# A change to a kernel

A Trainium2 kernel in raw Bass. Each change is traced through the code before it is run; then its result is given, and at the end why.

## The inputs

From the reference program:

~~~python
kernel_name = 'mk_seq_postln_d1_jaxref_r8_4d5402'
~~~

The reference program's inputs, by name, type and shape:

~~~text
L0_attn_x: float32 [16, 512, 128]
L0_attn_Win: float32 [772, 128]
L0_attn_conv_w: float32 [512, 4]
L0_attn_conv_b: float32 [512]
L0_attn_dt_bias: float32 [4]
L0_attn_A_log: float32 [4]
L0_attn_D: float32 [4]
L0_attn_norm_w: float32 [256]
L0_attn_Wout: float32 [128, 256]
L0_ffn_centroids: float32 [8, 128]
L0_ffn_W1: float32 [8, 128, 512]
L0_ffn_b1: float32 [8, 512]
L0_ffn_W2: float32 [8, 512, 128]
L0_ffn_b2: float32 [8, 128]
~~~

## The kernel

This version passes the check below. Parts that the changes do not touch are left out, as marked.

~~~python
from contextlib import ExitStack
import concourse.bass as bass
from concourse import mybir
from concourse.alu_op_type import AluOpType as ALU
F32 = mybir.dt.float32
BF16 = mybir.dt.bfloat16
I32 = mybir.dt.int32
U32 = mybir.dt.uint32
ACT = mybir.ActivationFunctionType
AX_X = mybir.AxisListType.X
P = 128
SEQS, TOKS = 16, 512
NC = TOKS // P
H, HD = 4, 64
DI = H * HD
CC = DI // P
XC = CC + 2
TAPS = 4
# ... lines 19 to 24 stand in the diff
REGION = TOKENS + P
# ... lines 26 to 30 left out
SEGS = 2 * E
assert FULL <= 2 * TOKS * EARLY // P - (E - 1)
assert COVER >= 2 * TOKS * EARLY // P + (E - 1) and COVER % 8 == 0
SPARE = E * REGION
LOG_TERMS = (13, 11, 9, 7, 5, 3)
# ... lines 36 to 38 left out
G0 = 2
Q = 32
KS = 3 * Q
NH = NC * H
POS_STEPS = 1
PLACE_STEPS = 5
# ... lines 45 to 49 left out
class Seq:
    def __init__(self, half, off):
        self.half, self.off = half, off
        self.n = 2 * half + off
        self.par = off % 2
        self.use = half + off // 2
    def plus(self, d):
        return Seq(self.half, self.off + d)
def wait(eng, sem, value):
    if not isinstance(value, int) or value > 0:
        eng.wait_ge(sem, value)
def build(nc, t, out):
    ctx = ExitStack()
    with ctx:
        def sb(name, shape, dt=F32):
            return ctx.enter_context(nc.sbuf_tensor(name, shape, dt))
        def bank(name):
            return ctx.enter_context(nc.psum_tensor(name, [P, 512], F32))
        def sem(name):
            return ctx.enter_context(nc.semaphore(name))
        sorted_rows = nc.dram_tensor("sorted_rows", [SPARE + E * P, ROW], F32, kind="Internal").ap()
        tile_list = nc.dram_tensor("tile_list", [TILES, 2], I32, kind="Internal").ap()
# ... lines 72 to 80 stand in the diff
        norm_w = sb("norm_w_sb", [P, CC])
        dt_bias = sb("dt_bias_sb", [P, H])
# ... lines 83 to 85 left out
        b1 = sb("b1_sb", [P, E * FB])
        b2 = sb("b2_sb", [P, E, P])
        ident = sb("ident", [P, P])
        upto = sb("upto", [P, P])
        after = sb("after", [P, P])
        before_b = sb("before_b", [P, P], BF16)
        ones = sb("ones", [P, P])
# ... lines 93 to 98 left out
        seg_row = sb("seg_row", [P, SEGS + 1])
        token_id = sb("token_id", [P, 2, NC])
# ... lines 101 to 107 stand in the diff
        sz = [sb(f"sz{i}", [P, CC, TOKS]) for i in range(2)]
        xD = [sb(f"xD{i}", [P, CC, TOKS]) for i in range(2)]
        vals = sb("vals", [P, SEQS, 5, NC * H])
# ... lines 111 to 114 left out
        S = [sb(f"S{i}", [KS, P], BF16) for i in range(2)]
# ... lines 116 to 122 left out
        Gm = sb("Gm", [P, NC, P])
        M = [sb(f"M{i}", [P, H, P]) for i in range(2)]
        Xdt = [sb(f"Xdt{i}", [P, DI]) for i in range(2)]
# ... lines 126 to 132 left out
        gt = sb("gt", [P, CC, TOKS])
        ms = sb("ms", [P, NC])
        rms = sb("rms", [P, NC])
        st = sb("st", [P, NC, 6])
        mv = sb("mv", [P, NC, 2])
# ... lines 138 to 147 stand in the diff
        topi = sb("topi", [P, NC, 8], U32)
# ... lines 149 to 174 left out
        xs = [spare[:, i * ROW:(i + 1) * ROW] for i in range(RING)]
        w1e = [xT[:, i, :] for i in range(4)]
# ... lines 177 to 187 stand in the diff
        yy = [big[:, 2 * i:2 * i + 2, :].rearrange("p k (c d) -> p k c d", c=NC)
              for big in (acc, xc[0]) for i in range(2)]
# ... lines 190 to 204 left out
        pl = [bank(f"pl{i}") for i in range(2)]
        p4 = bank("p4")
        p5 = bank("p5")
        p6 = bank("p6")
# ... lines 209 to 212 left out
        w_in = sem("w_in")
# ... lines 214 to 234 stand in the diff
                     "u_ready", "gate_step", "chosen_ready", "ms_ready", "pos_step", "rank_read",
                     "rows_ready", "parts_ready", "split_step")
# ... lines 237 to 244 stand in the diff
        table_out = sem("table_out")
        table_in = sem("table_in")
# ... lines 247 to 254 left out
        (sT_psum, w1e_ready, h_psum, hT_ready, ye_psum, ye_ready) = [sem(n) for n in names_b]
        fin_out = [sem(f"fin_out{i}") for i in range(FIN)]
# ... lines 257 to 264 stand in the diff
            if not isinstance(value, int):
# ... lines 266 to 269 left out
        x_seq = t["x"].rearrange("b (c p) d -> b p c d", p=P)
        out_seq = out.rearrange("b (p c) d -> b p c d", p=P)
        moe_seq = moe_rows.rearrange("(k b p c) d -> b p k c d", k=2, b=SEQS, p=P)
        def tokens(ap, n=H):
# ... lines 274 to 279 stand in the diff
            return isinstance(s.n, int) and s.n > SEQS - 1 - k
# ... lines 281 to 294 left out
        def _(dq):
            for k in range(2):
                dq.dma_start(land[k], x_seq[k]).then_inc(seq_in[k], 16)
            for dst, name in ((w_xbc[:, :], "w_xbc"), (dt_bias[:, :], "dt_bias"), (conv_w[:, :, :], "conv_w")):
# ... lines 299 to 305 stand in the diff
            def slot_dma(s, scan, project, route):
# ... lines 307 to 313 stand in the diff
            dq.dma_start(w1[:, :, :], t["w1"]).then_inc(moe_w_in, 16)
            dq.dma_start(w2[:, :, :, :], t["w2"]).then_inc(moe_w_in, 16)
# ... lines 316 to 383 left out
        def _(pe):
# ... lines 385 to 413 left out
            def enter_x(q):
                pe.wait_ge(seq_in[q], 16)
                wait(pe, xT_ready, q - 1)
                for c in range(NC):
                    mm = pe.transpose((p5, p7)[q % 2][:, c * P:(c + 1) * P], land[q][:, c, :], ident[:, :])
# ... lines 419 to 434 stand in the diff
                q = Seq(0, 0)
                pe.wait_ge(pool_const, 2)
# ... lines 437 to 442 stand in the diff
                project_block(q, 1)
                enter_x(2)
                for k in range(3, SEQS):
# ... lines 446 to 451 left out
                        project_block(q, 2)
# ... lines 453 to 458 stand in the diff
                        pe.wait_ge(picks_made, 1)
# ... lines 460 to 463 left out
                enter_dt(SEQS - 1)
# ... lines 465 to 470 stand in the diff
                for c in range(NC):
                    tok = slice(c * P, (c + 1) * P)
# ... lines 473 to 494 stand in the diff
                for k in range(1, NC):
                    mm = pe.matmul(p4[:, (k + 1) * E:(NC + 1) * E], ones_b[:, :], picked[:, 0:(NC - k) * E],
                                   start=False, stop=True, skip_group_check=True)
                mm.then_inc(rank_psum, 1)
# ... lines 499 to 519 left out
            def slot_pe(s, scan, project, route):
# ... lines 521 to 524 left out
                for c in range(NC):
                    tok = slice(c * P, (c + 1) * P)
                    n = NC * s.n + c
# ... lines 528 to 544 stand in the diff
                                      start=True, stop=True).then_inc(off_psum, 1)
                    if project:
                        project_block(q, c)
                    if project and c == 1:
                        if q.n == G0:
                            pe.wait_ge(parts_ready, 2)
# ... lines 551 to 557 stand in the diff
                        if c > 0:
# ... lines 559 to 564 left out
                        if c > 0:
                            pe.wait_ge(carried_ready, (NC - 1) * s.n + c)
                            for k in range(CC):
# ... lines 568 to 573 stand in the diff
                            if c == 0:
                                exponents(s, 2)
# ... lines 576 to 592 stand in the diff
                if scan:
                    pe.wait_ge(sq_done, NC * (s.n + 1))
                    pe.wait_ge(yv_ready, NC * (s.n + 1))
                    for c in range(NC):
                        for k in range(CC):
                            mm = pe.matmul(p7[:, c * PADN:(c + 1) * PADN], ysq[:, k, c * P:(c + 1) * P],
                                           ones[:, 0:PADN], start=(k == 0), stop=(k == CC - 1))
                    mm.then_inc(ss_psum, 1)
# ... lines 601 to 623 stand in the diff
            pe.wait_ge(state_ready, (NC - 1) * SEQS)
            pe.wait_ge(ms_ready, SEQS)
            up(0)
            transpose_rows(2)
# ... lines 628 to 651 stand in the diff
            def exp_exponents(n, c):
                act.wait_ge(diff_psum, n + 1)
# ... lines 654 to 657 left out
            def enter_dt(g, lo, hi):
                w = (hi - lo) * NC * H
                act.wait_ge(v_ready, g + 1)
                act.activation(ev[:, 0:w], v[:, 0:w], ACT.Abs).then_inc(abs_done, 1)
                act.wait_ge(abs_done, g + 1)
# ... lines 663 to 672 stand in the diff
                wait(act, decayed_ready, (NC - 2) * (q.n - 1))
                wait(act, carried_ready, (NC - 1) * (q.n - 1))
# ... lines 675 to 680 stand in the diff
                wait(act, diff_psum, NC * (q.n - 1))
                act.copy(S[q.par][:, :], o).then_inc(S_ready, 1)
# ... lines 683 to 700 left out
            def enter_all():
# ... lines 702 to 707 left out
                tap0(q, 1)
# ... lines 709 to 714 stand in the diff
                keep_parts(q, p6[0:KS, P:2 * P])
# ... lines 716 to 718 left out
                exp_exponents(0, 0)
# ... lines 720 to 729 stand in the diff
# ... lines 730 to 735 left out
            def normalise(r, k):
                if k == 0:
# ... lines 738 to 758 stand in the diff
                    enter_all()
                    return
                for c in range(NC):
                    n = NC * s.n + c
                    if scan and (c + 1 < NC or project):
# ... lines 764 to 769 stand in the diff
                        enter_dt(1, G0, SEQS)
# ... lines 771 to 779 left out
                    if project and c == 3:
# ... lines 781 to 788 stand in the diff
# ... lines 789 to 820 left out
            last = Seq(0, SEQS - 1)
            sent = (TILES - 3 - FIN_AT - 8) // FIN_TILES + 1
# ... lines 823 to 834 stand in the diff
# ... lines 835 to 844 left out
        def _(dve):
            def chain(s, base):
                count = [base]
                def link(ins, apart=False):
# ... lines 849 to 852 left out
                    else:
# ... lines 854 to 861 stand in the diff
            dve.memset(neg_half[:, :], -0.5).then_inc(const_ready, 1)
# ... lines 863 to 872 stand in the diff
                if j == 1:
                    dve.wait_ge(tap0_done, XC * q.n + k + 1)
# ... lines 875 to 880 left out
                if j < TAPS - 1:
                    ins.then_inc(tap_done, 1)
# ... lines 883 to 894 stand in the diff
                if k == 0:
                    dve.wait_ge(ev_ready, g + 1)
# ... lines 897 to 954 left out
            def residual(s):
                dve.wait_ge(out_psum, s.n + 1)
                dve.wait_ge(rms_ready, s.n + 1)
                dve.wait_ge(xres_in[s.par], 16 * (s.use + 1))
# ... lines 959 to 973 stand in the diff
                    ins = dve.bn_aggr(mv[:, k, :], st[:, k, :])
# ... lines 975 to 1021 left out
            def tiles_ahead(n, m):
                in_table(dve.tensor_tensor(q_ahead[:, 0:n, 0:m], ahead_of[:, 0:n, 0:m],
                                           q_tiles[:, 0:m].unsqueeze(1).broadcast_to([P, n, m]), ALU.mult))
                in_table(dve.tensor_reduce(ends[:, 0:n], q_ahead[:, 0:n, 0:m], AX_X, ALU.add))
            def row_steps(n):
                in_table(dve.tensor_tensor(steps[:, 0:n], jump[:, 1:n + 1], jump[:, 0:n], ALU.subtract))
                in_table(dve.tensor_scalar(steps[:, 0:n], steps[:, 0:n], 32.0, 1.0, ALU.mult, ALU.add))
# ... lines 1029 to 1053 left out
            def late_counts():
                count_rows(SEQS)
                count_tiles(tiles[:, :, :])
                in_table(dve.tensor_tensor(q_tiles[:, E:SEGS], tiles[:, 1, :], starts[:, 1, :], ALU.subtract))
            def late_jumps():
                first = starts[:, :, :].rearrange("p k e -> p (k e)")[:, 0:SEGS + 1]
                in_table(dve.tensor_tensor(jump[:, 1:SEGS + 2], first, ends[:, :], ALU.subtract))
                in_table(dve.scalar_tensor_tensor(out=jump[:, 1:SEGS + 2], in0=jump[:, 1:SEGS + 2],
                                                  scalar=float(P), in1=seg_row[:, :], op0=ALU.mult, op1=ALU.add))
# ... lines 1063 to 1082 left out
            def slot_dve(s, scan, project, route):
# ... lines 1084 to 1107 left out
                for c in range(NC):
                    n = NC * s.n + c
                    if project and c > 0:
                        tap(q, c - 1, 1)
# ... lines 1112 to 1118 stand in the diff
                    if scan and c > 0:
# ... lines 1120 to 1210 left out
            for j in range(TILES):
# ... lines 1212 to 1215 left out
                if j == 2:
# ... lines 1217 to 1244 stand in the diff
                    add_rows(n)
# ... lines 1246 to 1269 left out
        def _(pool):
# ... lines 1271 to 1328 left out
            def place_rows(r):
# ... lines 1330 to 1340 left out
                part = prow
# ... lines 1342 to 1351 stand in the diff
                link(pool.tensor_copy(slot[r.par][:, :, :], half[2][:, :, :, 0]))
                pool.tensor_scalar(token_id[:, :, :], token_id[:, :, :], 1.0, float(TOKS), ALU.mult,
                                   ALU.add).then_inc(slot_ready, 1)
            def scatter(q, c, k):
                if (c, k) == (0, 0):
                    wait_apart(pool, slot_ready, q.n + 1)
# ... lines 1358 to 1364 stand in the diff
                                   per_head(cur[s.par][:, 4, :], c), ALU.mult).then_inc(decayed_ready, 1)
            def decay_x(s, c):
                pool.wait_ge(Xdt_ready, NC * s.n + c + 1)
                wait(pool, state_psum, (NC - 1) * s.n + c - 1)
                pool.tensor_tensor(heads(Xdd[c % 2][:, :]), heads(Xdt[c % 2][:, :]),
                                   per_head(cur[s.par][:, 3, :], c), ALU.mult).then_inc(Xdd_ready, 1)
# ... lines 1371 to 1376 stand in the diff
                scatters = not (isinstance(s.n, int) and s.n < 2)
# ... lines 1378 to 1429 left out
            def root(n):
# ... lines 1431 to 1433 left out
                pool.tensor_tensor(fnb[n][:, :], fmv[n][:, :, 0], frs[n][:, :], ALU.mult).then_inc(fnb_ready, 1)
# ... lines 1435 to 1445 stand in the diff
                    add_experts(n)
# ... lines 1447 to 1466 left out
        w_z=arr(win[:, 0:DI]),
        w_xbc=arr(win[:, DI:DI + XC * P]),
        w_dt=arr(win[:, DI + XC * P:]),
        w_gate=arr(np.asarray(L0_ffn_centroids).T),
        w_out=arr(np.asarray(L0_attn_Wout).T.reshape(CC, P, P).transpose(1, 0, 2)),
        conv_w=arr(np.asarray(L0_attn_conv_w).reshape(XC, P, TAPS).transpose(1, 0, 2)),
        conv_b=arr(np.asarray(L0_attn_conv_b).reshape(XC, P).T),
        skip=arr(np.repeat(np.asarray(L0_attn_D), HD).reshape(CC, P).T),
        norm_w=arr(np.asarray(L0_attn_norm_w).reshape(CC, P).T),
        dt_bias=arr(np.broadcast_to(np.asarray(L0_attn_dt_bias), (P, H))),
        A_log=arr(np.broadcast_to(np.asarray(L0_attn_A_log), (P, H))),
        w1=arr(np.asarray(L0_ffn_W1).transpose(1, 0, 2)),
        b1=arr(np.asarray(L0_ffn_b1).reshape(E * FB, P).T),
# ... lines 1480 to 1489 left out
~~~

## The check

Each version is built for the chip and then run in the instruction-level simulator with its race detector on. The run must end, and the outputs must be finite and agree with the reference within bounds. A version can fail by a data race, a semaphore race, a deadlock, NaN or inf, wrong values, a read of memory that it has not written, or a refusal by the build. The simulator fills memory that was never written with NaN and refuses most reads of bytes that still belong to an earlier tile.

## Change 1, to the kernel above

~~~diff
--- before.py
+++ after.py
@@ -19,6 +19,9 @@
 E, FF = 8, 512
 FB = FF // P
 EPS = 1e-5
+DT = H + E
+OUTW = E + P
+G1 = 10
 PADN = 96
 TOKENS = SEQS * TOKS
 ROW = P + 2
@@ -72,9 +75,9 @@
         moe_rows = nc.dram_tensor("moe_rows", [2 * TOKENS, P], F32, kind="Internal").ap()
         w_z = sb("w_z", [P, DI])
         w_xbc = sb("w_xbc", [P, XC * P])
-        w_dt = sb("w_dt", [P, PADN])
-        w_gate = sb("w_gate", [P, PADN])
-        w_out = sb("w_out", [P, CC, P])
+        w_dt = sb("w_dt", [P, DT])
+        w_gate = sb("w_gate", [P, E])
+        w_out = sb("w_out", [P, CC, OUTW])
         conv_w = sb("conv_w_sb", [P, XC, TAPS])
         conv_b = sb("conv_b_sb", [P, XC])
         skip = sb("skip", [P, CC])
@@ -101,7 +104,8 @@
         region = sb("region", [P, E])
         next_row = sb("next_row", [P, E])
         pad_tile = sb("pad_tile", [P, ROW])
-        xres = [sb(f"xres{i}", [P, NC, P]) for i in range(2)]
+        xres = [sb(f"xres{i}", [P, NC, OUTW]) for i in range(2)]
+        x_logits = sb("x_logits", [P, SEQS, NC, E])
         xT = sb("xT", [P, SEQS, TOKS])
         acc = sb("acc", [P, XC, TOKS])
         xc = [sb(f"xc{i}", [P, XC, TOKS]) for i in range(2)]
@@ -138,10 +142,11 @@
         ve = sb("ve", [P, NC])
         rstd = sb("rstd", [P, NC])
         shift = sb("shift", [P, NC])
-        pair = [sb(f"pair{i}", [P, 2, NC, ROW]) for i in range(2)]
+        pair = [sb(f"pair{i}", [P, 2, NC, E + ROW]) for i in range(2)]
         rowA = [b[:, 0] for b in pair]
         rowB = [b[:, 1] for b in pair]
-        uT = sb("uT", [P, TOKS])
+        turned = sb("turned", [P, TOKS])
+        scaled = sb("scaled", [P, NC, E])
         eg = sb("eg", [P, NC, E])
         gates = sb("gates", [P, NC, E])
         top = sb("top", [P, NC, 8])
@@ -177,11 +182,11 @@
         hT = [xT[:, 4 + i, :].rearrange("p (f s) -> p f s", f=FB) for i in range(4)]
         sT = [xT[:, 8, i * P:(i + 1) * P] for i in range(4)]
         ye = [xT[:, 9 + i // 4, i % 4 * P:(i % 4 + 1) * P] for i in range(8)]
-        land = ([Gm[:, :, :], uT[:, :].rearrange("p (c d) -> p c d", c=NC)]
+        land = ([Gm[:, :, :], turned[:, :].rearrange("p (c d) -> p c d", c=NC)]
                 + [big[:, k, :].rearrange("p (c d) -> p c d", c=NC)
                    for big in (xc[1], sz[1], xD[1], ysq, gt) for k in range(2)]
                 + [xc[1][:, k, :].rearrange("p (c d) -> p c d", c=NC) for k in range(2, 4)]
-                + [rowB[0][:, :, 0:P], rowB[1][:, :, 0:P]])
+                + [rowB[0][:, :, E:OUTW], rowB[1][:, :, E:OUTW]])
         v, ev = (L[0][:, 2 * k:2 * k + 2, :].rearrange("p h s -> p (h s)") for k in range(2))
         sp = ([L[1][:, 2 * k:2 * k + 2, :].rearrange("p h s -> p (h s)") for k in range(2)]
               + [b2e_mem[:, 2 * k:2 * k + 2, :].rearrange("p k s -> p (k s)") for k in range(2)] + [tail[:, :]])
@@ -214,21 +219,25 @@
         w_early = sem("w_early")
         moe_w_in = sem("moe_w_in")
         a_log_in = sem("a_log_in")
-        padding_zero = sem("padding_zero")
+        gate_sum = sem("gate_sum")
+        w_dt_ready = sem("w_dt_ready")
+        gates_in = sem("gates_in")
+        fold_psum = sem("fold_psum")
+        folded = sem("folded")
         const_ready = sem("const_ready")
         const_step = sem("const_step")
         pool_const = sem("pool_const")
         seq_in = [sem(f"seq_in{i}") for i in range(SEQS)]
         xres_in = [sem(f"xres_in{i}") for i in range(2)]
         names_pe = ("xT_psum", "dt_psum", "proj_psum", "z_psum", "sums_psum", "diff_psum", "G_psum",
-                    "tr_psum", "off_psum", "y_psum", "state_psum", "ss_psum", "out_psum", "uT_psum",
-                    "logit_psum", "rank_psum", "S_psum")
-        (xT_psum, dt_psum, proj_psum, z_psum, sums_psum, diff_psum, G_psum, tr_psum, off_psum, y_psum,
-         state_psum, ss_psum, out_psum, uT_psum, logit_psum, rank_psum, S_psum) = [sem(n) for n in names_pe]
+                    "tr_psum", "B0_psum", "off_psum", "y_psum", "state_psum", "ss_psum", "out_psum",
+                    "rank_psum", "S_psum")
+        (xT_psum, dt_psum, proj_psum, z_psum, sums_psum, diff_psum, G_psum, tr_psum, B0_psum, off_psum, y_psum,
+         state_psum, ss_psum, out_psum, rank_psum, S_psum) = [sem(n) for n in names_pe]
         names_act = ("xT_ready", "abs_done", "ev_ready", "L_ready", "tap0_done", "Btok_ready", "sq_done", "cur_ready", "S_ready",
-                     "uT_ready", "rowB_ready", "eg_ready", "decays_ready", "xc_ready", "sz_ready",
+                     "rowB_ready", "eg_ready", "decays_ready", "xc_ready", "sz_ready",
                      "xD_ready")
-        (xT_ready, abs_done, ev_ready, L_ready, tap0_done, Btok_ready, sq_done, cur_ready, S_ready, uT_ready, rowB_ready,
+        (xT_ready, abs_done, ev_ready, L_ready, tap0_done, Btok_ready, sq_done, cur_ready, S_ready, rowB_ready,
          eg_ready, decays_ready, xc_ready, sz_ready, xD_ready) = [sem(n) for n in names_act]
         names_dve = ("x1_ready", "Gm_ready", "M_ready", "Xdt_ready", "v_ready", "yv_ready", "state_ready",
                      "sp_step", "a_ready", "tap_done", "conv_done", "carried_ready", "ln_step", "ve_ready", "shift_ready",
@@ -237,8 +246,8 @@
         (x1_ready, Gm_ready, M_ready, Xdt_ready, v_ready, yv_ready, state_ready, sp_step, a_ready,
          tap_done, conv_done, carried_ready, ln_step, ve_ready, shift_ready, u_ready, gate_step, chosen_ready,
          ms_ready, pos_step, rank_read, rows_ready, parts_ready, split_step) = [sem(n) for n in names_dve]
-        names_pool = ("slot_ready", "place_step", "picks_made", "Xdd_ready", "decayed_ready", "g_ready", "rms_ready", "rstd_ready")
-        (slot_ready, place_step, picks_made, Xdd_ready, decayed_ready, g_ready, rms_ready, rstd_ready) = [sem(n) for n in names_pool]
+        names_pool = ("slot_ready", "place_step", "picks_made", "Xdd_ready", "decayed_ready", "g_ready", "rms_ready", "rstd_ready", "scaled_ready")
+        (slot_ready, place_step, picks_made, Xdd_ready, decayed_ready, g_ready, rms_ready, rstd_ready, scaled_ready) = [sem(n) for n in names_pool]
         scattered = [[sem(f"scattered_{'AB'[k]}{i}") for k in range(2)] for i in range(2)]
         table_step = sem("table_step")
         found_ready = sem("found_ready")
@@ -257,8 +266,8 @@
         last_half = sem("last_half")
         (moe_sum, fin_step, fve_ready, frs_ready, fnb_ready, fout_ready) = [
             sem(n) for n in ("moe_sum", "fin_step", "fve_ready", "frs_ready", "fnb_ready", "fout_ready")]
-        W_EARLY = 5
-        W_LOADS = 6
+        W_EARLY = 6
+        W_LOADS = 5
         MOE_W_LOADS = 3
         CONSTS = 5
         def wait_apart(eng, sem, value):
@@ -274,6 +283,19 @@
             return ap.rearrange("p (c h) -> p c h", h=n)
         def per_head(ap, c):
             return ap[:, c * H:(c + 1) * H].unsqueeze(2).broadcast_to([P, H, HD])
+        def dt_place(q):
+            if q < G0:
+                return p6, NC * DT * q
+            if q < G1:
+                return pl[1], NC * DT * (q - G0)
+            return p4, P + NC * DT * (q - G1)
+        def dt_block(lo, hi):
+            o, at = dt_place(lo)
+            return o[:, at:at + (hi - lo) * NC * DT].rearrange("p (c e) -> p c e", e=DT)
+        def out_place(c):
+            return (p5, c * OUTW) if c + 1 < NC else (p4, 0)
+        def x0_bank(n):
+            return (p5, 0) if n == 1 else (p4, 2 * P)
         def heads(ap):
             return ap.rearrange("p (h d) -> p h d", h=H)
         def is_last(s, k):
@@ -299,7 +321,7 @@
                 dq.dma_start(dst, t[name]).then_inc(w_early, 16)
             for k in range(2, 6):
                 dq.dma_start(land[k], x_seq[k]).then_inc(seq_in[k], 16)
-            for dst, name in ((w_z[:, :], "w_z"), (skip[:, :], "skip"), (w_out[:, :, :], "w_out")):
+            for dst, name in ((w_z[:, :], "w_z"), (skip[:, :], "skip"), (w_out[:, :, E:OUTW], "w_out")):
                 dq.dma_start(dst, t[name]).then_inc(w_in, 16)
             for k in range(6, SEQS):
                 dq.dma_start(land[k], x_seq[k]).then_inc(seq_in[k], 16)
@@ -307,7 +329,7 @@
                 if project:
                     q = s.plus(1)
                     wait(dq, x1_ready, NC * (q.n - 1))
-                    dq.dma_start(xres[q.par][:, :, :], x_seq[q.n]).then_inc(xres_in[q.par], 16)
+                    dq.dma_start(xres[q.par][:, :, E:OUTW], x_seq[q.n]).then_inc(xres_in[q.par], 16)
             slot_dma(Seq(0, -1), False, True, False)
             slot_dma(Seq(0, 0), True, True, False)
             dq.wait_ge(z_psum, CC)
@@ -419,16 +441,42 @@
                 mm.then_inc(xT_psum, 1)
             def enter_dt(q):
                 pe.wait_ge(xT_ready, q + 1)
-                o, first = (p6, 0) if q < G0 else (pl[1], G0)
+                if q == 0:
+                    pe.wait_ge(w_dt_ready, 1)
+                if q == G1:
+                    pe.wait_ge(decays_ready, 1)
+                    pe.wait_ge(parts_ready, 1)
+                o, first = dt_place(q)
                 for c in range(NC):
-                    at = ((q - first) * NC + c) * H
-                    mm = pe.matmul(o[:, at:at + PADN], xT[:, q, c * P:(c + 1) * P], w_dt[:, :],
+                    at = first + c * DT
+                    mm = pe.matmul(o[:, at:at + DT], xT[:, q, c * P:(c + 1) * P], w_dt[:, :],
                                    start=True, stop=True, skip_group_check=True)
                 mm.then_inc(dt_psum, 1)
+            def sum_gates():
+                pe.wait_ge(const_step, 2)
+                pe.matmul(p6[:, 2 * P:2 * P + E], ones[:, :], w_gate[:, :], start=True, stop=True).then_inc(gate_sum, 1)
+            def turn_w_out():
+                pe.wait_ge(const_step, 3)
+                for k in range(CC):
+                    mm = pe.transpose(p4[:, (k + 1) * P:(k + 2) * P], w_out[:, k, E:OUTW], ident[:, :])
+                mm.then_inc(fold_psum, 1)
+            def fold_w_out():
+                pe.wait_ge(folded, 1)
+                for k in range(CC):
+                    mm = pe.matmul(p4[:, 3 * P + k * E:3 * P + (k + 1) * E], turned[:, k * P:(k + 1) * P],
+                                   w_dt[:, H:DT], start=True, stop=True)
+                mm.then_inc(fold_psum, 1)
+            def turn_first_x(q):
+                o, at = x0_bank(q.n)
+                pe.wait_ge(xc_ready, XC * q.n + CC)
+                for k in range(CC):
+                    mm = pe.transpose(o[:, at + k * P:at + (k + 1) * P], xc[q.par][:, k, 0:P], ident[:, :])
+                mm.then_inc(tr_psum, 1)
             def sums(lo, hi, masks, done):
                 for k, mask in enumerate(masks):
                     w = (hi - lo) * NC * H
-                    mm = pe.matmul(p4[:, k * w:(k + 1) * w], mask[:, :], vals[:, lo:hi, 1, :],
+                    at = k * w if done < 3 else OUTW
+                    mm = pe.matmul(p4[:, at:at + w], mask[:, :], vals[:, lo:hi, 1, :],
                                    start=True, stop=True, skip_group_check=True)
                 mm.then_inc(sums_psum, 1)
             def enter_all():
@@ -437,6 +485,7 @@
                 enter_x(0)
                 enter_x(1)
                 pe.wait_ge(w_early, 16 * W_EARLY)
+                sum_gates()
                 enter_dt(0)
                 project_block(q, 0)
                 enter_dt(1)
@@ -453,6 +502,7 @@
                     elif k == 7:
                         pe.wait_ge(parts_ready, 1)
                         pe.wait_ge(v_ready, 1)
+                        pe.wait_ge(gates_in, 1)
                         turn_parts(q, p6[0:KS, P:2 * P])
                         project_block(q, 3)
                     elif k == 9:
@@ -465,6 +515,9 @@
                 pe.wait_ge(S_ready, 1)
                 z_block(q, 1)
                 inner_products(q)
+                pe.wait_ge(v_ready, 2)
+                pe.wait_ge(gates_in, 3)
+                turn_first_x(q)
             def inner_products(q):
                 pe.wait_ge(xc_ready, XC * (q.n + 1))
                 wait(pe, ms_ready, q.n)
@@ -473,22 +526,9 @@
                     mm = pe.matmul(p7[:, tok], xc[q.par][:, CC, tok], xc[q.par][:, CC + 1, tok],
                                    start=True, stop=True)
                 mm.then_inc(G_psum, 1)
-            def turn_rows(r):
-                pe.wait_ge(u_ready, NC * (r.n + 1))
-                wait(pe, rank_read, r.n)
-                for k in range(NC):
-                    mm = pe.transpose(p4[:, k * P:(k + 1) * P], rowA[r.par][:, k, 0:P], ident[:, :])
-                mm.then_inc(uT_psum, 1)
-            def logits(r):
-                pe.wait_ge(uT_ready, r.n + 1)
-                for k in range(NC):
-                    mm = pe.matmul(p4[:, k * PADN:(k + 1) * PADN], uT[:, k * P:(k + 1) * P],
-                                   w_gate[:, :], start=True, stop=True)
-                mm.then_inc(logit_psum, 1)
             def ranks(r):
                 picked = chosen[:, :, :].rearrange("p c e -> p (c e)")
                 pe.wait_ge(chosen_ready, r.n + 1)
-                pe.wait_ge(eg_ready, r.n + 1)
                 pe.matmul(p4[:, E:(NC + 1) * E], ones_b[:, :], picked, start=True, stop=True)
                 pe.matmul(p4[:, 0:NC * E], before_b[:, :], picked, start=False, stop=True,
                           skip_group_check=True)
@@ -528,17 +568,24 @@
                     if scan and c != 1 and (c + 1 < NC or project):
                         if not route and c == 0:
                             pe.wait_ge(v_ready, 2)
+                            pe.wait_ge(gates_in, 2)
                         exponents(s if c + 1 < NC else q, (c + 1) % NC)
                     if scan:
                         pe.wait_ge(Xdt_ready, n) if not isinstance(n, int) or n > 0 else None
                         wait(pe, Btok_ready, (NC - 1) * s.n + c)
                         if c == 0:
                             wait(pe, x1_ready, NC * s.n)
-                        for k in range(CC):
-                            mm = pe.transpose(p5[:, k * P:(k + 1) * P], xc[s.par][:, k, tok], ident[:, :])
-                        if c + 1 < NC:
-                            mm = pe.transpose(p5[:, CC * P:(CC + 1) * P], xc[s.par][:, CC, tok], ident[:, :])
-                        mm.then_inc(tr_psum, 1)
+                        if c == 0:
+                            if s.n == 1:
+                                turn_first_x(s)
+                            pe.transpose(p5[:, CC * P:(CC + 1) * P], xc[s.par][:, CC, tok],
+                                         ident[:, :]).then_inc(B0_psum, 1)
+                        else:
+                            for k in range(CC):
+                                mm = pe.transpose(p5[:, k * P:(k + 1) * P], xc[s.par][:, k, tok], ident[:, :])
+                            if c + 1 < NC:
+                                mm = pe.transpose(p5[:, CC * P:(CC + 1) * P], xc[s.par][:, CC, tok], ident[:, :])
+                            mm.then_inc(tr_psum, 1)
                         if c > 0:
                             pe.wait_ge(state_ready, (NC - 1) * s.n + c)
                             pe.matmul(p6[:, 0:DI], xc[s.par][:, CC + 1, tok], state[(c - 1) % 2][:, :],
@@ -551,7 +598,12 @@
                             pe.wait_ge(decays_ready, 3)
                         if route:
                             wait(pe, rank_read, r.n)
+                        else:
+                            turn_w_out()
                         turn_parts(q, p4[0:KS, 0:P])
+                    if not route and c == 2:
+                        pe.wait_ge(S_ready, q.n + 1)
+                        fold_w_out()
                     if scan:
                         pe.wait_ge(M_ready, n + 1)
                         pe.wait_ge(Xdt_ready, n + 1)
@@ -568,6 +620,8 @@
                                 mm = pe.matmul(p7[:, k * P:(k + 1) * P], carried[:, k * P:(k + 1) * P],
                                                ident[:, :], start=False, stop=True, skip_group_check=True)
                         mm.then_inc(y_psum, 1)
+                        if c == 0 and s.n >= 2:
+                            ranks(s.plus(-2))
                         if c + 1 < NC:
                             pe.wait_ge(Btok_ready, (NC - 1) * s.n + c + 1)
                             pe.wait_ge(Xdd_ready, (NC - 1) * s.n + c + 1)
@@ -576,17 +630,10 @@
                                 pe.wait_ge(sz_ready, CC * (s.n + 1))
                             pe.matmul(p6[:, DI:2 * DI], Btok[c % 2][:, :], Xdd[c % 2][:, :],
                                       start=True, stop=True).then_inc(state_psum, 1)
-                    if route and c == 1:
-                        if project:
-                            pe.wait_ge(S_ready, q.n + 1)
-                        if isinstance(r.n, int) and r.n == 0:
-                            pe.wait_ge(decays_ready, 3)
-                        turn_rows(r)
-                    if route and c == 2:
-                        logits(r)
                 if not route:
                     pe.wait_ge(a_ready, 2)
                     pe.wait_ge(S_ready, 2)
+                    pe.wait_ge(folded, 2)
                     sums(G0, SEQS, (upto, after), 2)
                 if project:
                     z_block(q, 0)
@@ -601,23 +648,30 @@
                 if scan:
                     pe.wait_ge(g_ready, NC * (s.n + 1))
                     pe.wait_ge(Xdt_ready, NC * (s.n + 1))
+                    if not route:
+                        pe.wait_ge(folded, 2)
                     for c in range(NC):
+                        if c + 1 == NC:
+                            if not route:
+                                pe.wait_ge(decays_ready, 2)
+                                pe.wait_ge(parts_ready, 2)
+                                sums(G0, SEQS, (ones,), 3)
+                            elif project:
+                                pe.wait_ge(S_ready, q.n + 1)
+                                turn_first_x(q)
+                            else:
+                                pe.wait_ge(rank_read, s.n - 1)
+                        o, at = out_place(c)
                         for k in range(CC):
-                            mm = pe.matmul(p5[:, c * P:(c + 1) * P], gt[:, k, c * P:(c + 1) * P],
-                                           w_out[:, k, :], start=(k == 0), stop=(k == CC - 1))
+                            mm = pe.matmul(o[:, at:at + OUTW], gt[:, k, c * P:(c + 1) * P],
+                                           w_out[:, k, :], start=(k == 0), stop=(k == CC - 1), skip_group_check=True)
                     mm.then_inc(out_psum, 1)
-                if not route:
-                    pe.wait_ge(decays_ready, 2)
-                    pe.wait_ge(parts_ready, 2)
-                    sums(G0, SEQS, (ones,), 3)
                 if project:
                     inner_products(q)
                     z_block(q, 1)
                 if not project:
                     transpose_rows(0)
                     transpose_rows(1)
-                if route:
-                    ranks(r)
             slots(pe, slot_pe)
             last = Seq(0, SEQS - 1)
             pe.wait_ge(moe_w_in, 16 * MOE_W_LOADS)
@@ -628,24 +682,22 @@
             up(1)
             transpose_rows(3)
             for j in range(TILES):
-                if j == 10:
-                    turn_rows(last)
                 if j == 14:
-                    logits(last)
-                if j == 24:
+                    pe.wait_ge(rank_read, SEQS - 1)
                     ranks(last)
                 if j + 4 < TILES:
                     transpose_rows(j + 4)
                 if j + 2 < TILES:
                     up(j + 2)
+                if j == 0:
+                    ranks(Seq(0, SEQS - 2))
                 down(j)
         @block.scalar
         def _(act):
             act.dma_start(neg_a[:, :], t["A_log"]).then_inc(a_log_in, 16)
-            act.wait_ge(padding_zero, 2)
-            for dst, name in ((w_dt[:, 0:H], "w_dt"), (conv_b[:, :], "conv_b")):
+            for dst, name in ((w_dt[:, 0:H], "w_dt"), (w_gate[:, :], "w_gate"), (conv_b[:, :], "conv_b")):
                 act.dma_start(dst, t[name]).then_inc(w_early, 16)
-            for dst, name in ((w_gate[:, 0:E], "w_gate"), (norm_w[:, :], "norm_w"), (b1[:, :], "b1")):
+            for dst, name in ((norm_w[:, :], "norm_w"), (b1[:, :], "b1")):
                 act.dma_start(dst, t[name]).then_inc(w_in, 16)
             act.wait_ge(a_log_in, 16)
             act.activation(neg_a[:, :], neg_a[:, :], ACT.Exp).then_inc(const_step, 1)
@@ -663,10 +715,24 @@
                 act.activation(ev[:, 0:w], ev[:, 0:w], ACT.Exp, scale=-1.0).then_inc(ev_ready, 1)
             def decay(done, lo, hi, first, last):
                 act.wait_ge(sums_psum, done)
+                if done == 3:
+                    act.wait_ge(x1_ready, NC)
+                at = OUTW if done == 3 else 0
                 act.activation(vals[:, lo:hi, first:last, :],
-                               p4[:, 0:(last - first) * (hi - lo) * NC * H].rearrange(
+                               p4[:, at:at + (last - first) * (hi - lo) * NC * H].rearrange(
                                    "p (k n e) -> p n k e", k=last - first, e=NC * H),
                                ACT.Exp).then_inc(decays_ready, 1)
+            def keep_gates(lo, hi):
+                act.wait_ge(dt_psum, hi)
+                act.copy(x_logits[:, lo:hi, :, :].rearrange("p n c e -> p (n c) e"),
+                         dt_block(lo, hi)[:, :, H:DT]).then_inc(gates_in, 1)
+            def keep_turned():
+                act.wait_ge(fold_psum, 1)
+                act.wait_ge(S_psum, 2)
+                act.copy(turned[:, 0:CC * P], p4[:, P:(CC + 1) * P]).then_inc(folded, 1)
+            def keep_folded():
+                act.wait_ge(fold_psum, 2)
+                act.copy(w_out[:, :, 0:E], p4[:, 3 * P:3 * P + CC * E].rearrange("p (k e) -> p k e", e=E)).then_inc(folded, 1)
             def set_current(q):
                 wait(act, Xdt_ready, NC * (q.n - 1))
                 wait(act, Xdd_ready, (NC - 1) * (q.n - 1))
@@ -675,6 +741,9 @@
                 if isinstance(q.n, int) and q.n <= G0:
                     act.wait_ge(a_ready, 1 if q.n < G0 else 2)
                     act.wait_ge(decays_ready, 1 if q.n < G0 else 3)
+                    act.wait_ge(gates_in, 1 if q.n < G0 else 3)
+                wait(act, x1_ready, NC * (q.n - 1))
+                act.copy(xres[q.par][:, :, 0:E], x_logits[:, q.n, :, :])
                 act.copy(cur[q.par][:, :, :], vals[:, q.n, :, :]).then_inc(cur_ready, 1)
             def keep_parts(q, o):
                 act.wait_ge(S_psum, q.n + 1)
@@ -709,6 +778,7 @@
                 for k in range(2, 6):
                     enter_x(k)
                 decay(1, 0, G0, 2, 5)
+                keep_gates(0, G0)
                 tap0(q, 2)
                 enter_x(6)
                 enter_x(7)
@@ -720,10 +790,12 @@
                 set_current(q)
                 for k in range(10, 12):
                     enter_x(k)
+                keep_gates(G0, G1)
                 act.wait_ge(w_in, 16 * W_LOADS)
                 for k in range(XC):
                     activate(q, k)
                     enter_x(12 + k)
+                keep_gates(G1, SEQS)
                 for k in range(CC):
                     skip_part(q, k)
                 for k in range(CC):
@@ -738,21 +810,17 @@
                     act.wait_ge(shift_ready, r.n + 1)
                     act.wait_ge(rstd_ready, r.n + 1)
                     act.wait_ge(x1_ready, NC * (r.n + 1))
-                act.activation(rowA[r.par][:, k, 0:P], rowA[r.par][:, k, 0:P], ACT.Identity,
+                act.activation(rowA[r.par][:, k, E:OUTW], rowA[r.par][:, k, E:OUTW], ACT.Identity,
                                bias=shift[:, k:k + 1], scale=rstd[:, k:k + 1]).then_inc(u_ready, 1)
-            def keep_turned(r):
-                act.wait_ge(u_ready, NC * (r.n + 1))
-                act.wait_ge(uT_psum, r.n + 1)
-                act.copy(uT[:, :], p4[:, :]).then_inc(uT_ready, 1)
             def second_rows(r):
                 if not (isinstance(r.n, int) and r.n < 2):
                     act.wait_ge(scattered[r.par][1], 16 * NC * r.use)
-                act.copy(rowB[r.par][:, :, 0:P], rowA[r.par][:, :, 0:P]).then_inc(rowB_ready, 1)
+                act.wait_ge(u_ready, NC * (r.n + 1))
+                act.copy(rowB[r.par][:, :, E:OUTW], rowA[r.par][:, :, E:OUTW]).then_inc(rowB_ready, 1)
             def exp_logits(r):
-                act.wait_ge(logit_psum, r.n + 1)
-                act.activation(eg[:, :, :],
-                               p4[:, 0:NC * PADN].rearrange("p (c e) -> p c e", e=PADN)[:, :, 0:E],
-                               ACT.Exp, scale=-1.0).then_inc(eg_ready, 1)
+                act.wait_ge(scaled_ready, r.n + 1)
+                wait(act, chosen_ready, r.n)
+                act.activation(eg[:, :, :], scaled[:, :, :], ACT.Exp, scale=-1.0).then_inc(eg_ready, 1)
             def slot_act(s, scan, project, route):
                 q, r = s.plus(1), s.plus(-1)
                 if project and not scan:
@@ -764,6 +832,8 @@
                         exp_exponents(n + 1, c + 1)
                     if scan and c + 1 < NC:
                         act.wait_ge(Xdt_ready, n + 1)
+                        if c == 0:
+                            act.wait_ge(B0_psum, s.n + 1)
                         wait(act, state_psum, (NC - 1) * s.n + c - 1)
                         act.copy(Btok[c % 2][:, :], p5[:, CC * P:(CC + 1) * P]).then_inc(Btok_ready, 1)
                     if not route and c == 0:
@@ -781,8 +851,10 @@
                         set_current(q)
                     if scan and c > 0:
                         square(s, c - 1)
-                    if route and c == 1:
-                        keep_turned(r)
+                    if not route and c == 1:
+                        keep_turned()
+                    if not route and c == 2:
+                        keep_folded()
                     if route and c == 2:
                         second_rows(r)
                         exp_logits(r)
@@ -823,12 +895,10 @@
             for j in range(TILES):
                 if 4 <= j < 4 + NC:
                     normalise(last, j - 4)
-                if j == 12:
-                    keep_turned(last)
+                if j == 6:
+                    exp_logits(last)
                 if j == 13:
                     second_rows(last)
-                if j == 16:
-                    exp_logits(last)
                 n, step = divmod(j - FIN_AT - 8, FIN_TILES)
                 if 0 <= n < sent and step < 2:
                     finish(n, step)
@@ -854,8 +924,6 @@
                         dve.wait_ge(s, count[0])
                 return link
             link = chain(const_step, 1)
-            dve.memset(w_dt[:, :], 0.0).then_inc(padding_zero, 1)
-            dve.memset(w_gate[:, :], 0.0).then_inc(padding_zero, 1)
             dve.memset(parts[:, :, :], 0.0).then_inc(const_ready, 1)
             dve.memset(ones[:, :], 1.0).then_inc(const_ready, 1)
             dve.memset(ones_b[:, :], 1.0).then_inc(const_ready, 1)
@@ -863,10 +931,13 @@
             dve.wait_ge(const_step, 1)
             link(dve.tensor_scalar(neg_a[:, :], neg_a[:, :], -1.0, None, ALU.mult))
             dve.wait_ge(w_early, 16 * W_EARLY)
+            dve.wait_ge(gate_sum, 1)
+            dve.scalar_tensor_tensor(out=w_dt[:, H:DT], in0=p6[:, 2 * P:2 * P + E], scalar=-1.0 / P, in1=w_gate[:, :],
+                                     op0=ALU.mult, op1=ALU.add).then_inc(w_dt_ready, 1)
             def weigh_out():
                 dve.wait_ge(w_in, 16 * W_LOADS)
                 for k in range(CC):
-                    ins = dve.tensor_scalar(w_out[:, k, :], w_out[:, k, :], norm_w[:, k:k + 1], None, ALU.mult)
+                    ins = dve.tensor_scalar(w_out[:, k, E:OUTW], w_out[:, k, E:OUTW], norm_w[:, k:k + 1], None, ALU.mult)
                 link(ins)
             def tap(q, k, j):
                 done = (TAPS - 2) * (XC * q.n + k)
@@ -883,12 +954,14 @@
                 else:
                     ins.then_inc(conv_done, 1)
             def enter_dt(g, lo, hi):
-                o = (p6, pl[1])[g]
-                seqs, w = hi - lo, (hi - lo) * NC * H
                 dve.wait_ge(dt_psum, hi)
-                dve.tensor_tensor(tokens(v[:, 0:w]), tokens(o[:, 0:w]),
-                                  dt_bias[:, :].unsqueeze(1).broadcast_to([P, seqs * NC, H]),
-                                  ALU.add).then_inc(v_ready, 1)
+                if g == 1:
+                    dve.wait_ge(gates_in, 3)
+                for a, b in ((lo, hi),) if g == 0 else ((lo, G1), (G1, hi)):
+                    w = (b - a) * NC
+                    ins = dve.tensor_tensor(tokens(v[:, (a - lo) * NH:(b - lo) * NH]), dt_block(a, b)[:, :, 0:H],
+                                            dt_bias[:, :].unsqueeze(1).broadcast_to([P, w, H]), ALU.add)
+                ins.then_inc(v_ready, 1)
             def softplus_step(g, lo, hi, k):
                 seqs, w = hi - lo, (hi - lo) * NC * H
                 t1, ratio, wsq, pp, mx = (b[:, 0:w] for b in sp)
@@ -959,15 +1032,16 @@
                 if not (isinstance(s.n, int) and s.n < 2):
                     dve.wait_ge(scattered[s.par][0], 16 * NC * s.use)
                 for c in range(NC):
+                    o, at = out_place(c)
                     dve.scalar_tensor_tensor(
-                        out=rowA[s.par][:, c, 0:P], in0=p5[:, c * P:(c + 1) * P],
+                        out=rowA[s.par][:, c, 0:OUTW], in0=o[:, at:at + OUTW],
                         scalar=rms[:, c:c + 1], in1=xres[s.par][:, c, :],
                         op0=ALU.mult, op1=ALU.add).then_inc(x1_ready, 1)
             def statistics(s):
                 dve.wait_ge(x1_ready, NC * (s.n + 1))
                 wait(dve, u_ready, NC * s.n)
                 for k in range(NC):
-                    ins = dve.bn_stats(st[:, k, :], rowA[s.par][:, k, 0:P])
+                    ins = dve.bn_stats(st[:, k, :], rowA[s.par][:, k, E:OUTW])
                 ins.then_inc(ln_step, 1)
                 wait_apart(dve, ln_step, LN_STEPS * s.n + 1)
                 for k in range(NC):
@@ -1112,7 +1186,8 @@
                     if scan:
                         dve.wait_ge(tr_psum, n + 1)
                         wait(dve, Xdd_ready, (NC - 1) * s.n + max(c - 1, 0))
-                        dve.tensor_tensor(heads(Xdt[c % 2][:, :]), heads(p5[:, 0:DI]),
+                        o, at = x0_bank(s.n) if c == 0 else (p5, 0)
+                        dve.tensor_tensor(heads(Xdt[c % 2][:, :]), heads(o[:, at:at + DI]),
                                           per_head(cur[s.par][:, 0, :], c), ALU.mult).then_inc(Xdt_ready, 1)
                     if route and c == 0:
                         statistics(r)
@@ -1217,28 +1292,28 @@
                     shift_rows(last)
                 if j == 4:
                     late_starts()
-                if j == 18:
+                if j == 8:
                     gate_values(last)
-                if j == 19:
+                if j == 9:
                     gate_tops(last)
-                if j == 20:
+                if j == 10:
                     gate_places(last)
-                if j == 21:
+                if j == 11:
                     gate_picks(last)
-                if j == 26:
+                if j == 16:
                     take_ranks(last)
-                if j == 27:
+                if j == 17:
                     dve.wait_ge(rank_read, SEQS)
                     dve.tensor_copy(pad_at[:, :], next_row[:, :]).then_inc(pads_known, 1)
+                if j == 20:
+                    late_counts()
+                if j == 23:
+                    tiles_ahead(SEGS + 1, SEGS)
+                if j == 26:
+                    late_jumps()
+                if j == 28:
+                    row_steps(SEGS + 1)
                 if j == 30:
-                    late_counts()
-                if j == 33:
-                    tiles_ahead(SEGS + 1, SEGS)
-                if j == 36:
-                    late_jumps()
-                if j == 38:
-                    row_steps(SEGS + 1)
-                if j == 40:
                     find_tiles(1, SEGS + 1)
                 n, step = divmod(j - FIN_AT, FIN_TILES)
                 if 0 <= n < EARLY and step == 0:
@@ -1342,10 +1417,10 @@
                 for k in range(3):
                     w = E >> (k + 1)
                     if k == 1:
-                        pool.tensor_tensor(pair[r.par][:, :, :, P + 1], top[:, :, 0:2].rearrange("p c k -> p k c"),
+                        pool.tensor_tensor(pair[r.par][:, :, :, OUTW + 1], top[:, :, 0:2].rearrange("p c k -> p k c"),
                                            gain[:, :].unsqueeze(1).broadcast_to([P, 2, NC]), ALU.mult)
                     if k == 2:
-                        pool.tensor_copy(pair[r.par][:, :, :, P].bitcast(I32), token_id[:, :, :])
+                        pool.tensor_copy(pair[r.par][:, :, :, OUTW].bitcast(I32), token_id[:, :, :])
                     link(pool.tensor_tensor(half[k][:, :, :, :], part[:, :, :, 0:w], part[:, :, :, w:2 * w],
                                             ALU.add))
                     part = half[k]
@@ -1358,7 +1433,7 @@
                 pool.indirect_dma_start(
                     out=sorted_rows[:, :],
                     out_offset=bass.IndirectOffsetOnAxis(slot[q.par][:, c, k:k + 1], 0),
-                    in_=(rowA, rowB)[k][q.par][:, c, :], in_offset=None).then_inc(scattered[q.par][k], 16)
+                    in_=(rowA, rowB)[k][q.par][:, c, E:E + ROW], in_offset=None).then_inc(scattered[q.par][k], 16)
             def decay_state(s, c):
                 pool.wait_ge(state_ready, (NC - 1) * s.n + c)
                 pool.tensor_tensor(heads(decayed[:, :]), heads(state[(c - 1) % 2][:, :]),
@@ -1371,6 +1446,11 @@
             def root_rows(r):
                 pool.wait_ge(ve_ready, r.n + 1)
                 pool.tensor_tensor(rstd[:, :], ve[:, :], neg_half[:, :], ALU.pow).then_inc(rstd_ready, 1)
+                pool.wait_ge(rstd_ready, r.n + 1)
+                pool.wait_ge(x1_ready, NC * (r.n + 1))
+                wait(pool, eg_ready, r.n)
+                pool.tensor_tensor(scaled[:, :, :], rowA[r.par][:, :, 0:E],
+                                   rstd[:, :].unsqueeze(2).broadcast_to([P, NC, E]), ALU.mult).then_inc(scaled_ready, 1)
             def slot_pool(s, scan, project, route):
                 q, r = s.plus(1), s.plus(-1)
                 old = s.plus(-2)
@@ -1435,11 +1515,11 @@
             root_rows(Seq(0, SEQS - 1))
             place_rows(Seq(0, SEQS - 2))
             for j in range(TILES):
-                for r, first in ((Seq(0, SEQS - 2), 2), (Seq(0, SEQS - 1), 32)):
+                for r, first in ((Seq(0, SEQS - 2), 2), (Seq(0, SEQS - 1), 27)):
                     at, step = divmod(j - first, 3)
                     if 0 <= at < 2 * NC and step == 0:
                         scatter(r, at % NC, at // NC)
-                if j == 29:
+                if j == 25:
                     place_rows(Seq(0, SEQS - 1))
                 n, step = divmod(j - FIN_AT, FIN_TILES)
                 if 0 <= n < EARLY and step == 0:
~~~

### Trace

1. Hunks in order.
 - Constants: DT=12, OUTW=136, G1=10.
 - Tiles: `w_dt`, `w_gate`, `w_out`, `xres` and `pair` are resized. `x_logits`, `turned` and `scaled` are new. `land[1]` is now in `turned`.
 - Semaphores: `padding_zero`, `uT_*` and `logit_psum` go. `gate_sum`, `w_dt_ready`, `gates_in`, `fold_psum`, `folded`, `B0_psum` and `scaled_ready` arrive. W_EARLY=6, W_LOADS=5.
 - PE: `dt_place`, `sum_gates`, `turn_w_out`, `fold_w_out` and `turn_first_x` are new. The fourth out block goes to `p4`, `ranks` comes one slot later, and sums 3 move.
 - ACT: `keep_gates`, `keep_turned` and `keep_folded` are new, with an `xres` copy in `set_current`. `exp_logits` reads `scaled`.
 - DVE: centred gate weights, a split `enter_dt`, a 136-wide residual and an earlier tail.
 - Pool: `scaled`, shifted row columns, earlier placing.

2. Arithmetic. Logits of a normalised row equal rstd times x1 times (Wg minus its column mean), up to sign. `ones`ᵀ·`w_gate` gives the column sum and `scalar=-1.0 / P` with add centres it. x1 = rms·(g·W_out)+x, so the extra columns need x·Wc and W_out·Wc. `w_dt[:, H:DT]` gives the first. `turned` as the stationary operand (output dims on partitions) gives [inner, E] per k, the second. The residual applies the same rms. Exact algebra.

3. Load counts. Early loads: w_xbc, dt_bias, conv_w, w_dt, w_gate, conv_b = 6. Others: w_z, skip, w_out, norm_w, b1 = 5. Both match. The padding memsets are unnecessary, since matmuls now read exactly 12 columns: four DMA'd, eight written before `w_dt_ready`.

4. `const_step`: ACT's Exp gives 1, the negation 2, `weigh_out` 3. `sum_gates` waits 2, which is after the `ones` memset on the same DVE queue. `turn_w_out` waits 3, so it reads weighted rows. The call of `weigh_out` is left out; its own wait is only on loads.

5. Entry banks. Sequences 0-1 use `p6` 0..96, 2-9 use `pl[1]` 0..384, 10-15 use `p4` 128..416. The gate sum sits at `p6` 256..264, and PE's first dt write waits `w_dt_ready`. Could ACT and DVE read `p6` together? `keep_gates(0, G0)` follows `decay(1...)`, whose sums depend on values that began with `v_ready` 1, so DVE has finished. For the second group DVE waits `gates_in` 3, so the ACT reads come first. PE enters `p4` at q=10 after `decays_ready` 1 and `parts_ready` 1.

6. Progress of entry: `keep_gates(G1, SEQS)` needs dt 16, hence xT 16, and `enter_x(12 + k)` for k=3 precedes it. `turn_first_x(q)` for sequence 0 writes `p4` 256..512 over old dt columns, after `v_ready` 2 and `gates_in` 3. No cycle in the printed lines.

7. `tr_psum`: sequence 0 gets one from entry and three for c=1..3. Sequence 1 does `turn_first_x(s)` in its slot on `p5`. Sequence 2 is turned in slot 1's out loop, sequence 15 in slot 14's. The total before (s, c) is 4s+c+1, matching `tr_psum, n + 1`. B is counted apart by `B0_psum` s+1, which ACT waits for at c==0.

8. Slot 0 on `p4`. Xdt(0,0) reads 256..512; PE waits `Xdt_ready` 1 before reaching c==1. `turn_w_out` writes 128..384 and `turn_parts` writes 0..128. `keep_turned` waits `fold_psum` 1 and `S_psum` 2, so ACT does not read during PE's write. The fold waits `folded` 1 and `S_ready` 2, and writes 384..400. Sums 2 (0..448) wait `folded` 2.

9. Sums 3 take 136..360 and out block c=3 takes 0..136. ACT `decay` 3 waits `x1_ready` 4, after DVE's residual read. PE now waits `parts_ready` 2 before the last out block: does DVE split parts before `residual(0)`? Those calls are left out, so this possible cycle stays unproved.

10. Middle trip, slot 5. At c=0 PE waits `x1_ready` 20, so residual(4) has left `p4`. After `Xdt_ready` 21, Xdt(5,0) has been read, then `ranks` for sequence 3 writes 0..40. `turn_parts` waits `rank_read` 4, which is that rank. `turn_first_x` for 6 waits `S_ready` 7, then out block 3 shares the bank. Does DVE read Xdt(6,0) during that block? DVE has residual(5) first, since PE needs `x1_ready` 24 before later transposes; residual waits `out_psum` 6. The Trainium skill's PSUM page says a start clears bits but not data, and the transposed columns are never accumulated on.

11. `s.n >= 2` has no isinstance guard although other lines carry one. The body of `slots` is left out, so whether `s.n` is ever a register cannot be told.

12. `xres` columns 0..8. ACT writes them after `x1_ready` 4(q-1), i.e. after residual(q-2); the DMA covers 8..136. The read in `residual(q)` follows `out_psum`, which follows `cur_ready` through Xdt, and the ACT queue is strict FIFO. `x_logits` for q=2 needs `gates_in` 2, and ACT waits for 3.

13. `scaled`. Pool waits its own `rstd_ready`, plus `x1_ready` and `eg_ready` r for reuse. ACT waits `scaled_ready` r+1 and `chosen_ready` r before overwriting `eg`. Rows A are overwritten only after `scattered`, which depends on the picks and hence on `scaled`. `normalise` touches only 8..136. `second_rows` gained the `u_ready` wait that old `keep_turned` carried.

14. Removed `eg_ready` wait in `ranks`: logits no longer live in `p4`, so it protected nothing that remains.

15. Tail. Ranks 0..13 run in slots 2..15, rank 14 at j=0, rank 15 at j=14 after `rank_read` 15. Slot 15's last out block waits `rank_read` 14. Rank 14 writes `p4` 0..40 while residual(15) may read `p4`; no printed PE wait names `x1_ready` 64, and `chosen_ready` 15 belongs to an earlier sequence. The waits inside `up` and `transpose_rows` are left out, so neither race nor order is shown. The same holds for whether DVE takes rank 14 ahead of work that `up(2)` needs.
 DVE's later steps keep their order: picks 11, ranks 16, counts 20, find 30. Pool places at 25 and scatters 27..48, after sequence 14's scatters end at 23.

16. Space: xres +256 B, x_logits 2048, pair 512, scaled 128, w_out 64, minus 336 and 352, about +2.3 KiB. A total cannot be formed. Operands are legal: each DVE instruction has at most one PSUM tensor input, and Pool reads SBUF only.

17. Weighing: printed lines close arithmetic, counts and `p4` reuse inside the slots. The riskiest new access is out block 3 in `p4`, closed in the slots by `x1_ready` at c==0. Open are the tail's rank 14 and the part split before the last out block. The forecast is a pass, with a race on `p4` or a deadlock as the alternatives.

Verdict before the run: it passes the check (chance of passing: 66 in 100).

### Result

The version failed with a data race.

~~~text
PsumBankConflict: PSUM bank conflict (core 0): DVE READ(p5) and the earlier PE WRITE(p5) both use PSUM bank 5, partitions 0-31, and nothing orders them: the earlier instruction is PE instruction #255 and engine DVE is only synchronized with PE instructions through #254.
Prior Instruction I-2872 :  PE Matmult out=[dt.float32@p5_set+256:[[512, 128], [1, 128]]] in=[dt.float32@ident_set:[[128, 128], [1, 128]], dt.float32@xc1_set+1024:[[2048, 128], [1, 128]]] start_tensor_calc=True stop_tensor_calc=True is_transpose=True tile_size=(128, 128) tile_position=(0, 0)  update:S[B0_psum]++1
Current Instruction I-18883 : DVE TensorTensor wait:S[Xdd_ready]>=3 out=[dt.float32@Xdt0_set:[[256, 128], [1, 256]]] in=[dt.float32@p5_set:[[512, 128], [1, 256]], dt.float32@cur1_set:[[80, 128], [1, 4], [0, 64]]] op=AluOpType.mult  update:S[Xdt_ready]++1
~~~

## Trying a fix

The message names the DVE product that reads `p5` into Xdt0; its `Xdd_ready` 3 fits s.n = 1, c = 0. PE #255 is the transpose of xc1's third block into `p5`, counted by `B0_psum`. For sequence 1, `turn_first_x(s)` fills the same bank and raises `tr_psum` to 5 at #254. DVE waits for that 5, so PE may still write #255. The change's early increment before the B transpose causes this. A repair can put both transposes before `tr_psum` 5. Swapping them does so; ACT stays apart, because it waits `Xdt_ready` before reading B. A `B0_psum` wait in DVE would also serve, but needs a wait for one sequence only. Likewise, the tail's `ranks(Seq(0, SEQS - 2))` writes `p4` without naming residual(15)'s reads; it gets an `x1_ready` wait.

~~~diff
--- before.py
+++ after.py
@@ -577,8 +577,8 @@
                             wait(pe, x1_ready, NC * s.n)
                         if c == 0:
+                            pe.transpose(p5[:, CC * P:(CC + 1) * P], xc[s.par][:, CC, tok],
+                                         ident[:, :]).then_inc(B0_psum, 1)
                             if s.n == 1:
                                 turn_first_x(s)
-                            pe.transpose(p5[:, CC * P:(CC + 1) * P], xc[s.par][:, CC, tok],
-                                         ident[:, :]).then_inc(B0_psum, 1)
                         else:
                             for k in range(CC):
@@ -691,4 +691,5 @@
                     up(j + 2)
                 if j == 0:
+                    pe.wait_ge(x1_ready, NC * SEQS)
                     ranks(Seq(0, SEQS - 2))
                 down(j)
~~~

With the swap, `tr_psum` 5 follows both `p5` writes, and ACT's read of B follows `Xdt_ready` 5. All counts stay the same. The tail wait is for residual(15), whose four reads need only `out_psum` 16 from PE, already issued. A deadlock is possible if DVE needs rank 14 or later PE work before that residual; its place is left out. Another bank conflict or a tail cycle that this race hid remains the main alternative to a pass. Chance of passing: 77 in 100.

The patched version passed the check.

The run confirms that the patched version passes in the simulator; it was not run on a chip. The swap cures the `p5` fault and gives up B's late place behind sequence 1's x transposes. The `x1_ready` wait rests on left-out lines; no run reported a conflict there.

## Why change 1 failed

Disjoint columns do not separate two engines: the Trainium skill's PSUM page counts bank and quadrant. It measures a TensorE write overlapping a VectorE read as `PSUM_COLLISION` with wrong data, so a chip run could go wrong; whether these two overlap in time was not run. Before the change one increment followed all three transposes. The TensorE page says matmuls complete in program order, so an increment on the later transpose covers the earlier one.

The trace in hindsight. Step 7 went wrong. It wrote "Sequence 1 does `turn_first_x(s)` in its slot on `p5`" and "B is counted apart by `B0_psum`", then checked only counts. It did not ask which PE write to `p5` follows the increment that DVE waits for, although the printed hunk shows one.

Step 10 gave a false reason: PE needing `x1_ready` 24 does not order DVE's own read of Xdt(6,0) after `residual(5)`. DVE's queue order could, but those calls are not printed. Step 17 repeated the error: it called out block 3 closed by `x1_ready` at c==0, a wait that PE reaches only after it has issued that block. It also never listed sequence 1's special bank.

The waits that step 9 asked about also stand in the patched version; its run ended, so they close no cycle there. The possible race of step 15 on `p4` is closed there by the added `x1_ready` wait, so its run does not show whether left-out lines already ordered it. The order in which DVE takes rank 14 is still not printed.

To carry over. When a change splits one semaphore increment over several PSUM writes into two, check for each reader on another engine that no later write to the same bank and quadrant, even at disjoint columns, follows the increment it waits for, unless another wait orders that write and the read, and trace any sequence given its own bank separately.
